# A change to a kernel

A Trainium2 kernel in Tile for eight cores. Each change is traced through the code before it is run; then its result is given, and at the end why.

## The inputs

From the reference program:

~~~python
kernel_name = 'mk_seq_preln_d2_jaxref_r8_ab8d63'
~~~

The reference program's inputs, by name, type and shape, before any split over the cores:

~~~text
L0_attn_x: bfloat16 [1, 1024, 256]
L0_attn_Wq: bfloat16 [256, 256]
L0_attn_Wk: bfloat16 [256, 256]
L0_attn_Wv: bfloat16 [256, 256]
L0_attn_Wo: bfloat16 [256, 256]
L0_ffn_w_gate_up: bfloat16 [2048, 256]
L0_ffn_w_down: bfloat16 [256, 1024]
L1_attn_wq: bfloat16 [256, 2048]
L1_attn_wk: bfloat16 [256, 512]
L1_attn_wv: bfloat16 [256, 512]
L1_attn_wo: bfloat16 [2048, 256]
L1_ffn_w_fc: bfloat16 [1024, 256]
L1_ffn_w_proj: bfloat16 [256, 1024]
~~~

## The kernel

This version passes the check below.

~~~python
from contextlib import ExitStack
import numpy as np
import ml_dtypes
from concourse import mybir
import concourse.bass as bass
ACT = mybir.ActivationFunctionType
ALU = mybir.AluOpType
AX = mybir.AxisListType
BF = mybir.dt.bfloat16
F32 = mybir.dt.float32
G = [list(range(8))]
ALL = ("core_a", "core_b", "hbm")
def input_shard_spec():
    return {
        "L0_attn_x": (None, ALL, None),
        "L0_ffn_w_gate_up": (ALL, None),
        "L0_ffn_w_down": (None, ALL),
        "L1_attn_wq": (None, ALL),
        "L1_attn_wk": (None, ALL),
        "L1_attn_wv": (None, ALL),
        "L1_ffn_w_fc": (ALL, None),
        "L1_ffn_w_proj": (None, ALL),
    }
def _bf(a):
    return np.ascontiguousarray(np.asarray(a, np.float32).astype(ml_dtypes.bfloat16))
def _tables():
    t = np.arange(1024, dtype=np.float32)
    fr = (np.float32(10000.0) ** (-np.arange(0, 64, 2, dtype=np.float32) / np.float32(64))).astype(np.float32)
    th = np.outer(fr, t).astype(np.float32)
    cos, sin = np.cos(th), np.sin(th)
    cos2, sin2 = np.repeat(cos, 2, 0), np.stack([-sin, sin], 1).reshape(64, 1024)
    cosT = np.concatenate([cos2] * 2, 0)
    sinT = np.concatenate([sin2] * 2, 0)
    kT = np.concatenate([cos2, sin2], 0)
    return cosT, sinT, kT
def kernel(tc, ins, outs):
    nc = tc.nc
    out = outs[0]
    V, S, P, T, SP = nc.vector, nc.scalar, nc.gpsimd, nc.tensor, nc.sync
    E = mybir.EngineType
    cos_np, sin_np, ktab_np = _tables()
    tabs_d = nc.inline_tensor(_bf(np.stack([cos_np, sin_np, ktab_np], 1)), name="ropetab")
    consts_np = np.zeros((128, 384), np.float32)
    consts_np[:, 0:128] = np.eye(128)
    consts_np[:, 128:256] = np.triu(np.ones((128, 128)))
    pp = np.arange(128) % 64
    consts_np[:, 256:384] = pp[:, None] == pp[None, :]
    consts_d = nc.inline_tensor(_bf(consts_np), name="constsb")
    with tc.sbuf_pool(name="w", bufs=1) as wp, tc.sbuf_pool(name="rot", bufs=3) as rp, \
         tc.psum_pool(name="psS", bufs=2) as pS, ExitStack() as banks, \
         tc.manual_schedule(engines={E.PE, E.Activation, E.DVE, E.Pool, E.SP}), ExitStack() as stack:
        def psS(cols=1024, dt=F32):
            return pS.tile([128, cols], dt, name="s", tag="s")
        small = {}
        def split(b, o):
            banks.close()
            for nm, bufs in (("b", b), ("o", o)):
                small[nm] = banks.enter_context(tc.psum_pool(name=f"ps{nm}{b}", bufs=bufs, reuse_waits="tile"))
        split(2, 2)
        def psB(cols=512, dt=F32):
            return small["b"].tile([128, cols], dt, name="b", tag="b")
        def psO(cols=512, dt=F32):
            return small["o"].tile([128, cols], dt, name="o", tag="o")
        def sb(shape, nm, dt=BF):
            return wp.tile(shape, dt, name=nm)
        xs = sb([128, 256], "xs")
        cst = sb([128, 384], "cst")
        wgu, wdn = sb([128, 2, 256], "wgu"), sb([128, 2, 128], "wdn")
        wfc, wpj = sb([128, 256], "wfc"), sb([128, 2, 128], "wpj")
        wq0, wk0, wv0, wo0 = (sb([128, 2, 256], n) for n in ("wq0", "wk0", "wv0", "wo0"))
        wq1, wk1, wv1 = sb([128, 2, 256], "wq1"), sb([128, 2, 64], "wk1"), sb([128, 2, 64], "wv1")
        tabs, wo1 = sb([128, 3, 1024], "tabs"), sb([128, 16, 257], "wo1")
        r2 = lambda n: ins[n].rearrange("(t p) f -> p t f", p=128)
        ident, tri, sel = cst[:, 0:128], cst[:, 128:256], cst[:, 256:384]
        xall, w0a = sb([128, 8, 256], "xall"), sb([128, 8, 772], "w0a")
        xT, w1a = sb([128, 8, 2, 128], "xT"), sb([128, 8, 512], "w1a")
        oT, oa = sb([128, 8, 256], "oT"), sb([128, 8, 256], "oa")
        oka, okb = sb([128, 8, 2], "oka"), sb([128, 2], "okb")
        oT2, oa2 = sb([128, 8, 256], "oT2"), sb([128, 8, 256], "oa2")
        SP.dma_start(out=xs[:], in_=ins["L0_attn_x"][0])
        SP.dma_start(out=cst[:], in_=consts_d[:, :])
        SP.dma_start(out=wgu[:], in_=r2("L0_ffn_w_gate_up"))
        SP.dma_start(out=wdn[:], in_=r2("L0_ffn_w_down"))
        SP.dma_start(out=wfc[:], in_=ins["L1_ffn_w_fc"][:, :])
        SP.dma_start(out=wpj[:], in_=r2("L1_ffn_w_proj"))
        SP.dma_start(out=wk0[:], in_=r2("L0_attn_Wk"))
        SP.dma_start(out=wq0[:], in_=r2("L0_attn_Wq"))
        S.preload_act_table_set("natural_log_exp_and_others")
        e5, e6 = sb([128, 1], "e5", F32), sb([128, 1], "e6", F32)
        onesf = sb([128, 128], "onesf", F32)
        clc = sb([128, 2], "clc", F32)
        CL = float((128.0 - 1e-6) / 128.0)
        junk = sb([128, 512], "junk")
        vS = sb([128, 8, 65], "vS")
        V.memset(junk[:], 0.25)
        V.memset(e5[:], 1e-5)
        V.memset(e6[:], 1e-6)
        V.memset(onesf[:], 1.0)
        V.memset(clc[:, 0:1], CL)
        V.memset(clc[:, 1:2], -CL)
        def warm(n, mk=psS):
            d = mk()
            for _ in range(n):
                T.matmul(d[:, 0:512], lhsT=junk[:, 0:128], rhs=junk[:], start=True, stop=True)
        def stats(src, nm):
            st = sb([128, 6], "st" + nm, F32)
            mv = sb([128, 2], "mv" + nm, F32)
            V.bn_stats(st[:], src)
            V.bn_aggr(mv[:], st[:])
            return mv
        def rstd(var, eps, nm):
            rs = sb([128, 1], "rs" + nm, F32)
            S.activation(rs[:], var, ACT.Ln, bias=eps[:])
            S.activation(rs[:], rs[:], ACT.Exp, scale=-0.5)
            return rs
        def norm(src, nm, eps, want=False):
            mv = stats(src, nm)
            rs = rstd(mv[:, 1:2], eps, nm)
            y = sb([128, 256], "y" + nm)
            V.tensor_scalar(y[:], src, mv[:, 0:1], rs[:], ALU.subtract, ALU.mult)
            return (y, mv) if want else y
        def transp2(src, mk):
            pt = mk(256, BF)
            for i in range(2):
                T.transpose(pt[:, i * 128:(i + 1) * 128], src[:, i * 128:(i + 1) * 128], ident)
            return pt
        two = lambda ap: ap.rearrange("p (n f) -> p n f", n=2)
        warm(7)
        xn = norm(xs[:], "1", e5)
        w0m = sb([128, 772], "w0m")
        gs = sb([128, 2], "gs", F32)
        pw = psB(768, BF)
        for o in range(2):
            for k in range(2):
                T.transpose(pw[:, k * 256 + o * 128:k * 256 + o * 128 + 128], wgu[:, o, k * 128:(k + 1) * 128], ident)
        for k in range(2):
            T.transpose(pw[:, 512 + k * 128:640 + k * 128], wdn[:, k, :], ident)
        S.copy(w0m[:, 0:768], pw[:])
        V.tensor_reduce(gs[:, 0:1], wfc[:], axis=AX.X, op=ALU.add, apply_absolute_value=True)
        V.tensor_reduce(gs[:, 1:2], wpj[:], axis=AX.XY, op=ALU.add, apply_absolute_value=True)
        V.tensor_copy(w0m[:, 768:770], gs[:])
        V.tensor_tensor(w0m[:, 770:772], gs[:], w0m[:, 768:770], ALU.subtract)
        cc = stack.enter_context(tc.collective(replica_groups=G, shared_outs=[xall[:], w0a[:], xT[:], w1a[:], oT[:], oa[:], oka[:], oT2[:], oa2[:]], sems=9))
        sx, sw0, sxT, sw1, soT, soa, sok, soT2, soa2 = cc.sems
        def send(dst, src, sem, repeat):
            return cc.remote_dma_broadcast_einops(dst, src, remote_sem=sem, repeat=repeat)
        n1 = send(xall[:], xn[:], sx, "R p f -> S p R f")
        n2 = send(w0a[:], w0m[:], sw0, "R p f -> S p R f")
        P.memset(vS[:], 1.0)
        onesb, mh = sb([128, 128], "onesb"), sb([128, 1], "mh", F32)
        P.memset(onesb[:], 1.0)
        P.memset(mh[:], -0.5)
        P.memset(okb[:], 1.0)
        cc.wait_inc(sx, n1, acquire=[xall[:]])
        V.memset(wv0[:, 0, 0:1], 0.0)
        SP.dma_start(out=wv0[:], in_=r2("L0_attn_Wv"))
        SP.dma_start(out=wo0[:], in_=r2("L0_attn_Wo"))
        pt = transp2(xn[:], psO)
        xnT = sb([128, 2, 128], "xnT")
        S.copy(xnT[:], two(pt[:]))
        pw2 = psB(512, BF)
        for k in range(2):
            T.transpose(pw2[:, k * 128:(k + 1) * 128], wfc[:, k * 128:(k + 1) * 128], ident)
            T.transpose(pw2[:, 256 + k * 128:384 + k * 128], wpj[:, k, :], ident)
        wT1 = sb([128, 512], "wT1")
        S.copy(wT1[:], pw2[:])
        warm(6)
        Gh, Gl, Th, Tl = (sb([128, 2, 256], n) for n in ("Gh", "Gl", "Th", "Tl"))
        for m in range(2):
            g_ = psB(256)
            for r in range(8):
                T.matmul(g_[:], lhsT=xall[:, r, m * 128:(m + 1) * 128], rhs=xall[:, r, :], start=r == 0, stop=r == 7)
            S.copy(Gh[:, m, :], g_[:])
            V.tensor_tensor(Gl[:, m, :], g_[:], Gh[:, m, :], ALU.subtract)
        sc0 = float(1.0 / np.sqrt(8.0))
        warm(1)
        ts = [psO(256), psO(256)]
        n = 0
        for src in (Gh, Gl):
            for k in range(2):
                for m in range(2):
                    T.matmul(ts[m][:], lhsT=src[:, k, m * 128:(m + 1) * 128], rhs=wk0[:, k, :], start=n == 0, stop=n == 3)
                n += 1
        for m in range(2):
            S.activation(Th[:, m, :], ts[m][:], ACT.Copy, scale=-sc0)
            V.scalar_tensor_tensor(Tl[:, m, :], ts[m][:], -sc0, Th[:, m, :], ALU.mult, ALU.subtract)
        warm(1)
        ss = [psB(256), psB(256)]
        n = 0
        for src in (Th, Tl):
            for k in range(2):
                for m in range(2):
                    T.matmul(ss[m][:], lhsT=wq0[:, k, m * 128:(m + 1) * 128], rhs=src[:, k, :], start=n == 0, stop=n == 3)
                n += 1
        pv = psO(256)
        for f in range(2):
            for k in range(2):
                T.matmul(pv[:, f * 128:(f + 1) * 128], lhsT=wv0[:, k, f * 128:(f + 1) * 128], rhs=xnT[:, k, :], start=k == 0, stop=k == 1)
        vT = sb([128, 2, 128], "vT")
        A, wos, B = (sb([128, 2, 256], n) for n in ("A", "wos", "B"))
        mn, sm, rsm = (sb([128, 2], n, F32) for n in ("mn", "sm", "rsm"))
        for m in range(2):
            V.tensor_reduce(mn[:, m:m + 1], ss[m][:], axis=AX.X, op=ALU.min)
        for m in range(2):
            S.activation(A[:, m, :], ss[m][:], ACT.Exp, bias=mn[:, m:m + 1], scale=-1.0, accum_out=sm[:, m:m + 1])
        S.copy(vT[:], two(pv[:]))
        for m in range(2):
            V.reciprocal(rsm[:, m:m + 1], sm[:, m:m + 1])
            V.tensor_scalar(wos[:, m, :], wo0[:, m, :], rsm[:, m:m + 1], None, ALU.mult)
        warm(4)
        bs = [psB(256), psB(256)]
        for k in range(2):
            for m in range(2):
                T.matmul(bs[m][:], lhsT=A[:, k, m * 128:(m + 1) * 128], rhs=wos[:, k, :], start=k == 0, stop=k == 1)
        S.copy(B[:, 0, :], bs[0][:])
        V.tensor_copy(B[:, 1, :], bs[1][:])
        warm(1)
        p_ = psO(256)
        for k in range(2):
            T.matmul(p_[:], lhsT=vT[:, k, :], rhs=B[:, k, :], start=k == 0, stop=k == 1)
        x1 = sb([128, 256], "x1", F32)
        V.tensor_tensor(x1[:], p_[:], xs[:], ALU.add)
        SP.dma_start(out=wq1[:], in_=r2("L1_attn_wq"))
        SP.dma_start(out=wk1[:], in_=r2("L1_attn_wk"))
        SP.dma_start(out=wv1[:], in_=r2("L1_attn_wv"))
        SP.dma_start(out=tabs[:], in_=tabs_d[:, :, :])
        SP.dma_start(out=wo1[:, :, 0:256], in_=r2("L1_attn_wo"))
        cc.wait_inc(sw0, n2, acquire=[w0a[:]])
        gsum, gam, thr, nthr = (sb([128, 2], n, F32) for n in ("gsum", "gam", "thr", "nthr"))
        x1n = norm(x1[:], "2", e5)
        S.preload_act_table_set("silu_and_others")
        warm(8)
        pt = transp2(x1n[:], psO)
        x1T = sb([128, 2, 128], "x1T")
        V.tensor_copy(x1T[:], two(pt[:]))
        V.tensor_reduce(gsum[:], w0a[:, :, 768:772].rearrange("p r (h t) -> p t r h", h=2), axis=AX.XY, op=ALU.add)
        t3_ = [psS(), psS()]
        gb = [t[:, 0:256] for t in t3_] + [psB(256)[:], psO(256)[:]]
        ub = [t[:, 512:768] for t in t3_] + [psB(256)[:], psO(256)[:]]
        def gu(dst, t, j):
            for k in range(2):
                T.matmul(dst[:, j * 128:(j + 1) * 128], lhsT=w0a[:, t // 2, k * 256 + (t % 2) * 128:k * 256 + (t % 2) * 128 + 128],
                         rhs=x1T[:, k, :], start=k == 0, stop=k == 1)
        sg, h0 = sb([128, 1024], "sg"), sb([128, 1024], "h0")
        for hf in range(4):
            for j in range(2):
                gu(gb[hf], 2 * hf + j, j)
            for j in range(2):
                gu(ub[hf], 8 + 2 * hf + j, j)
            sl = slice(hf * 256, hf * 256 + 256)
            S.activation(sg[:, sl], gb[hf], ACT.Silu)
            V.tensor_tensor(h0[:, sl], ub[hf], sg[:, sl], ALU.mult)
        S.preload_act_table_set("natural_log_exp_and_others")
        pg = psB(2)
        T.matmul(pg[:], lhsT=onesf[:], rhs=gsum[:], start=True, stop=True)
        p_ = psS()[:, 0:256]
        for i in range(8):
            T.matmul(p_, lhsT=h0[:, i * 128:(i + 1) * 128], rhs=w0a[:, i, 512:768], start=i == 0, stop=i == 7)
        V.tensor_scalar(gam[:], pg[:], 1.0 / (1024 * 256), None, ALU.mult)
        V.tensor_scalar(thr[:], gam[:], 1e-6, 0.5, ALU.add, ALU.mult)
        gi2 = sb([128, 2], "gi2", F32)
        V.tensor_tensor(gi2[:], gam[:], gam[:], ALU.mult)
        V.reciprocal(gi2[:], gi2[:])
        V.tensor_scalar(nthr[:], thr[:], -1.0, None, ALU.mult)
        x2 = sb([128, 256], "x2", F32)
        V.tensor_tensor(x2[:], p_, x1[:], ALU.add)
        x2n, mv3 = norm(x2[:], "3", e5, True)
        warm(8)
        pt = transp2(x2n[:], psO)
        x2T = sb([128, 2, 128], "x2T")
        V.tensor_copy(x2T[:], two(pt[:]))
        warm(9)
        w1m, lt = sb([128, 512], "w1m"), sb([128, 512], "lt")
        for i in range(2):
            sl = slice(i * 256, i * 256 + 256)
            V.tensor_scalar(lt[:, sl], wT1[:, sl], nthr[:, i:i + 1], None, ALU.is_lt)
            V.scalar_tensor_tensor(w1m[:, sl], wT1[:, sl], thr[:, i:i + 1], lt[:, sl], ALU.is_gt, ALU.subtract)
        wqi = [sb([128, 2, 4, 32, 2], f"wqi{v}") for v in range(2)]
        wqv = wq1[:].rearrange("p k (h a j) -> p k h a j", h=4, a=2)
        wkd = sb([128, 2, 2, 32, 2], "wkd")
        for v in range(2):
            for a in range(2):
                for k in range(2):
                    P.tensor_copy(wqi[v][:, k, :, :, a], wqv[:, k, :, a ^ v, :])
                P.tensor_copy(wkd[:, :, v, :, a], wk1[:, :, (a ^ v) * 32:(a ^ v) * 32 + 32])
        f1, f2 = sb([128, 16, 128], "f1", F32), sb([128, 16, 64], "f2", F32)
        P.tensor_tensor(f1[:], wo1[:, :, 0:128], wo1[:, :, 128:256], ALU.add)
        P.tensor_tensor(f2[:], f1[:, :, 0:64], f1[:, :, 64:128], ALU.add)
        n3 = send(xT[:], x2T[:], sxT, "R p k f -> S p R k f")
        n4 = send(w1a[:], w1m[:], sw1, "R p f -> S p R f")
        cc.wait_inc(sxT, n3, acquire=[xT[:]])
        x2c = sb([128, 256], "x2c", F32)
        ws = sb([128, 16], "ws", F32)
        qT = sb([128, 4, 2, 256], "qT")
        kT = sb([128, 1024], "kT")
        aT = sb([128, 8, 2, 128], "aT")
        wq_f = [w[:].rearrange("p k (m h) j a -> p k m (h j a)", m=2) for w in wqi]
        def kmm(dst, c):
            for k in range(2):
                T.matmul(dst, lhsT=wkd[:, k].rearrange("p v j a -> p (v j a)"), rhs=xT[:, 2 * c:2 * c + 2, k, :], start=k == 0, stop=k == 1)
        t3 = {}
        def kmul(src, c):
            t3[c] = rp.tile([128, 256], BF, name="t3", tag="t3", bufs=4)
            V.tensor_tensor(t3[c][:], src, tabs[:, 2, c * 256:(c + 1) * 256], ALU.mult)
        def kfin(c, copy, mk=psB, pre=None):
            if pre:
                pre()
            kd = mk(256)
            T.matmul(kd[:], lhsT=sel, rhs=t3[c][:], start=True, stop=True)
            copy(kT[:, c * 256:(c + 1) * 256], kd[:])
        tq = {}
        def qmm(dst, c, v):
            for m in range(2):
                for k in range(2):
                    T.matmul(dst[:, m * 256:(m + 1) * 256], lhsT=wq_f[v][:, k, m, :], rhs=xT[:, 2 * c:2 * c + 2, k, :], start=k == 0, stop=k == 1)
        tq3 = sb([128, 2, 2, 256], "tq3")
        def qtile(dst, j, v):
            for m in range(2):
                for k in range(2):
                    T.matmul(dst[:, m * 128:(m + 1) * 128], lhsT=wq_f[v][:, k, m, :], rhs=xT[:, j, k, :], start=k == 0, stop=k == 1)
        def qtmul(src, j, v):
            q0 = 128 * (j % 2)
            V.tensor_tensor(tq3[:, v, :, q0:q0 + 128], two(src), tabs[:, v, j * 128:(j + 1) * 128].unsqueeze(1).to_broadcast([128, 2, 128]), ALU.mult)
        def qmul(src, c, v):
            tq[v] = rp.tile([128, 2, 256], BF, name=f"t{v}", tag=f"t{v}")
            V.tensor_tensor(tq[v][:], two(src), tabs[:, v, c * 256:(c + 1) * 256].unsqueeze(1).to_broadcast([128, 2, 256]), ALU.mult)
        qc, qw = sb([128, 3, 2, 256], "qc"), sb([128, 3, 2, 256], "qw")
        qp = {}
        def qhalf(c, m):
            if m == 0:
                qp[c] = psB()
            for k in range(2):
                T.matmul(qp[c][:, m * 256:(m + 1) * 256], lhsT=wq_f[0][:, k, m, :], rhs=xT[:, 2 * c:2 * c + 2, k, :], start=k == 0, stop=k == 1)
            if m == 1:
                V.tensor_copy(qc[:, c], two(qp[c][:]))
                qswap(c, c + 1)
        def qswap(c0, c1):
            for a in range(2):
                SP.dma_start(out=qw[bass.ds(a, 64, step=2), c0:c1], in_=qc[bass.ds(1 - a, 64, step=2), c0:c1])
        tr = {}
        def qrope(c, v):
            tr[c, v] = rp.tile([128, 2, 256], BF, name=f"t{v}", tag=f"t{v}")
            V.tensor_tensor(tr[c, v][:], (qc, qw)[v][:, c], tabs[:, v, c * 256:(c + 1) * 256].unsqueeze(1).to_broadcast([128, 2, 256]), ALU.mult)
            if v:
                V.tensor_tensor(qT[:, c], tr[c, 0][:], tr[c, 1][:], ALU.add)
        def vmm(v_, r0, r1):
            for r in range(r0, r1):
                for k in range(2):
                    T.matmul(v_[:, r * 64:(r + 1) * 64], lhsT=xT[:, r, k, :], rhs=wv1[:, k, :], start=k == 0, stop=k == 1)
        sc1 = 0.125
        full = lambda c, kt: [(2 * c, kt), (2 * c + 1, kt)]
        steps = [[(6, 0), (6, 1)], [(7, 0), (7, 1)]] + [full(3, kt) for kt in range(2, 7)] + [[(7, 7), (3, 3)]] + [full(1, kt) for kt in range(3)]
        steps += [full(0, 0), [(1, 1), (5, 5)], full(2, 4)] + [full(2, kt) for kt in range(2)] + [[(4, 2), (4, 3)], [(5, 2)], [(5, 3)]]
        left = {j: j + 1 for j in range(8)}
        pool_masks = {(3, 3), (2, 2), (5, 5), (4, 4)}
        o_t = {}
        def scores(n):
            st = steps[n]
            sp = psS()
            s4 = sp[:].rearrange("p (g m f) -> p g m f", g=2, m=2)
            whole = len(st) == 2 and st[0][1] == st[1][1] and st[1][0] == st[0][0] + 1
            w = 128 * len(st)
            for i, (j, kt) in enumerate(st[:1] if whole else st):
                c, q0, n_ = j // 2, 128 * (j % 2), 256 if whole else 128
                parts = [tq3[:, 0], tq3[:, 1]] if n < 2 else [qT[:, c]]
                for v, src in enumerate(parts):
                    for g in range(2):
                        T.matmul(s4[:, g, :, 128 * i:128 * i + n_], lhsT=kT[64 * g:64 * g + 64, kt * 128:(kt + 1) * 128],
                                 rhs=src[64 * g:64 * g + 64, :, q0:q0 + n_], start=v == 0, stop=v == len(parts) - 1)
            pt = rp.tile([128, 2, 2, 256], BF, name="pt", tag="pt", bufs=8)
            S.activation(pt[:, :, :, 0:w], s4[:, :, :, 0:w], ACT.Exp, scale=sc1)
            return pt
        def mask(n, pt):
            for i, (j, kt) in enumerate(steps[n]):
                if j == kt:
                    dg = pt[:, :, :, 128 * i:128 * i + 128].rearrange("p g m f -> p (g m) f")
                    (P if (j, kt) in pool_masks else V).tensor_tensor(dg, dg, tri.unsqueeze(1).to_broadcast([128, 4, 128]), ALU.mult)
        pend = []
        def flush(mk=None, copy=None):
            _, j, an = pend.pop(0)
            tp = (mk or psB)(256, BF)
            for m in range(2):
                T.transpose(tp[:, m * 128:(m + 1) * 128], an[:, 128 * m:128 * m + 128], ident)
            (copy or V.tensor_copy)(aT[:, j], two(tp[:, 0:256]))
        def pvmm(n, pt, it):
            for i, (j, kt) in enumerate(steps[n]):
                first = left[j] == j + 1
                left[j] -= 1
                if first:
                    o_t[j] = psO(260)
                o3 = o_t[j][:].rearrange("p (h f) -> p h f", h=4)
                for g in range(2):
                    for m in range(2):
                        T.matmul(o3[:, 2 * m + g, :], lhsT=pt[:, g, m, i * 128:i * 128 + 128], rhs=vS[:, kt, :],
                                 start=first and g == 0 and m == 0, stop=left[j] == 0, skip_group_check=True)
                if left[j] == 0:
                    an = rp.tile([128, 256], BF, name="an", tag="an", bufs=4)
                    rec = rp.tile([128, 4], F32, name="rec", tag="rec")
                    V.reciprocal(rec[:], o3[:, :, 64])
                    V.tensor_tensor(an[:].rearrange("p (h f) -> p h f", h=4), o3[:, :, 0:64], rec[:].unsqueeze(2).to_broadcast([128, 4, 64]), ALU.mult)
                    pend.append((it, j, an))
        sqk, sqq = sb([128, 1024], "sqk"), sb([128, 4, 2, 256], "sqq")
        nmx, okv, okf = sb([128, 2], "nmx"), sb([1, 4], "okv", F32), sb([1, 1], "okf", mybir.dt.int32)
        def sq_k(sl):
            P.tensor_tensor(sqk[:, sl], kT[:, sl], kT[:, sl], ALU.mult)
        def sq_q(c):
            P.tensor_tensor(sqq[:, c], qT[:, c], qT[:, c], ALU.mult)
        def norms():
            pn = psB(16)
            for i in range(8):
                for m in range(2):
                    T.matmul(pn[:, i:i + 1], lhsT=sqq[:, i // 2, m, 128 * (i % 2):128 * (i % 2) + 128], rhs=onesb[:, 0:1], start=m == 0, stop=m == 1)
            for i in range(8):
                T.matmul(pn[:, 8 + i:9 + i], lhsT=sqk[:, 128 * i:128 * i + 128], rhs=onesb[:, 0:1], start=True, stop=True)
            V.tensor_reduce(nmx[:], pn[:].rearrange("p (a b) -> p a b", a=2), axis=AX.X, op=ALU.max)
        def bound():
            pb = psB(256, BF)
            for i in range(2):
                T.transpose(pb[0:1, 128 * i:128 * i + 128], nmx[:, i:i + 1], ident)
            V.tensor_reduce(okv[:, 0:2], pb[0:1].rearrange("p (a b) -> p a b", a=2), axis=AX.X, op=ALU.max)
            V.tensor_tensor(okv[:, 2:3], okv[:, 0:1], okv[:, 1:2], ALU.mult)
            V.tensor_scalar(okb[0:1, 0:1], okv[:, 2:3], float(2 * (8 * 60.0) ** 2), None, ALU.is_le)
        def safe_attention():
            ptr = psB(128, BF)
            T.transpose(ptr[:], tri, ident)
            negm = sb([128, 128], "negm", F32)
            V.tensor_scalar(negm[:], ptr[:], 1.0, 1e30, ALU.subtract, ALU.mult)
            fmx, fex, fpt = sb([128, 2], "fmx", F32), sb([128, 1024], "fex"), sb([128, 1024], "fpt")
            frc, fan = sb([128, 4], "frc", F32), sb([128, 256], "fan")
            S.preload_act_table_set("natural_log_exp_and_others")
            for j in range(8):
                w = 128 * (j + 1)
                o = psO(260)
                o3 = o[:].rearrange("p (h f) -> p h f", h=4)
                for h in range(4):
                    m, g = h // 2, h % 2
                    sp = psS()
                    for a in range(0, w, 512):
                        b = min(w, a + 512)
                        T.matmul(sp[:, a:b], lhsT=qT[64 * g:64 * g + 64, j // 2, m, 128 * (j % 2):128 * (j % 2) + 128],
                                 rhs=kT[64 * g:64 * g + 64, a:b], start=True, stop=True)
                    V.tensor_tensor(sp[:, w - 128:w], sp[:, w - 128:w], negm[:], ALU.add)
                    V.tensor_reduce(fmx[:, 0:1], sp[:, 0:w], axis=AX.X, op=ALU.max)
                    V.tensor_scalar(fmx[:, 1:2], fmx[:, 0:1], -sc1, None, ALU.mult)
                    S.activation(fex[:, 0:w], sp[:, 0:w], ACT.Exp, bias=fmx[:, 1:2], scale=sc1)
                    pb = psB(1024, BF)
                    for kt in range(j + 1):
                        T.transpose(pb[:, 128 * kt:128 * kt + 128], fex[:, 128 * kt:128 * kt + 128], ident)
                    V.tensor_copy(fpt[:, 0:w], pb[:, 0:w])
                    for kt in range(j + 1):
                        T.matmul(o3[:, h, :], lhsT=fpt[:, 128 * kt:128 * kt + 128], rhs=vS[:, kt, :],
                                 start=h == 0 and kt == 0, stop=h == 3 and kt == j, skip_group_check=True)
                V.reciprocal(frc[:], o3[:, :, 64])
                V.tensor_tensor(fan[:].rearrange("p (h f) -> p h f", h=4), o3[:, :, 0:64], frc[:].unsqueeze(2).to_broadcast([128, 4, 64]), ALU.mult)
                tp = psB(256, BF)
                for m in range(2):
                    T.transpose(tp[:, m * 128:(m + 1) * 128], fan[:, 128 * m:128 * m + 128], ident)
                V.tensor_copy(aT[:, j], two(tp[:]))
        split(1, 3)
        k0, q6 = psB(256), [psO(256), psO(256)]
        q7 = psO()
        kmm(k0[:], 0)
        for v in range(2):
            qtile(q6[v][:], 6, v)
        qtile(q7[:, 0:256], 7, 0)
        kmul(k0[:], 0)
        for v in range(2):
            qtmul(q6[v][:], 6, v)
        kfin(0, S.copy)
        qtile(q7[:, 256:512], 7, 1)
        k12 = psO()
        kmm(k12[:, 0:256], 1)
        for v in range(2):
            qtmul(q7[:, 256 * v:256 * v + 256], 7, v)
        pts = {n: scores(n) for n in range(2)}
        kmul(k12[:, 0:256], 1)
        V.tensor_tensor(qT[:, 3], tq3[:, 0], tq3[:, 1], ALU.add)
        kfin(1, V.tensor_copy, psO)
        kmm(k12[:, 256:512], 2)
        kmul(k12[:, 256:512], 2)
        for m in range(2):
            qhalf(1, m)
        def k3():
            k3_ = psO(256)
            kmm(k3_[:], 3)
            kmul(k3_[:], 3)
        vt = []
        def vmm_():
            vt.append(psO())
            vmm(vt[0], 0, 4)
        def vcopy():
            V.tensor_copy(vS[:, :, 0:64], vt[0][:].rearrange("p (r f) -> p r f", r=8))
        side = {0: lambda: (kfin(2, V.tensor_copy, psO), k3(), sq_q(3)),
                1: lambda: (vmm_(), qrope(1, 0)),
                2: lambda: (kfin(3, V.tensor_copy, psO), sq_k(slice(0, 768)), qhalf(0, 0), qhalf(0, 1)),
                3: lambda: (vmm(vt[0], 4, 8), qrope(1, 1), vcopy()), 4: lambda: sq_q(1),
                5: lambda: V.tensor_scalar(x2c[:], x2[:], mv3[:, 0:1], None, ALU.subtract),
                6: lambda: qrope(0, 0), 7: lambda: (sq_k(slice(768, 1024)), qrope(2, 0), qrope(0, 1)),
                8: lambda: sq_q(0), 14: lambda: sq_q(2)}
        N = len(steps)
        done = 0
        for n in range(N):
            if n + 2 < N:
                pts[n + 2] = scores(n + 2)
            mask(n, pts[n])
            if n == 4:
                for m in range(2):
                    qhalf(2, m)
            if n == 9:
                qrope(2, 1)
            while done <= n - (5 if n < 6 else 4 if n < 8 else 3 if n < 10 else 2 if n < N - 4 else 1):
                pvmm(done, pts.pop(done), n)
                done += 1
            if n in side:
                side[n]()
            if pend and pend[0][0] < n - 1 and n < N - 2:
                flush()
        pvmm(N - 1, pts[N - 1], N)
        for mk in (psB, psO, psS):
            if len(pend) > 1:
                flush(mk, S.copy)
        flush(psS)
        split(2, 2)
        V.tensor_reduce(ws[:], f2[:], axis=AX.X, op=ALU.add)
        V.tensor_scalar(wo1[:, :, 256], ws[:], 1.0 / 256, None, ALU.mult)
        rsW = sb([128, 256], "rsW", F32)
        def tail(oT_, oa_, soT_, soa_, again):
            S.preload_act_table_set("gelu_and_others")
            if not again:
                cc.wait_inc(sw1, n4, acquire=[w1a[:]])
            n5 = cc.remote_dma_broadcast_einops(oT_[:], aT[:].rearrange("p s m f -> p s (m f)"), remote_sem=soT_, rearrange="R p S f -> S p R f")
            cc.wait_inc(soT_, n5, acquire=[oT_[:]])
            if not again:
                norms()
                pr = psB(256)
                for i in range(8):
                    T.matmul(pr[:], lhsT=onesb[:], rhs=w1a[:, i, 256:512], start=i == 0, stop=i == 7)
                V.tensor_copy(rsW[:], pr[:])
                warm(3)
            p_ = psO(257)
            for t in range(16):
                T.matmul(p_[:], lhsT=oT_[:, t // 2, (t % 2) * 128:(t % 2) * 128 + 128], rhs=wo1[:, t, :], start=t == 0, stop=t == 15)
            pm = sb([128, 1], "pm", F32)
            y4, z4 = sb([128, 256], "y4"), sb([128, 256], "z4")
            g4, cp4, sl4 = sb([128, 1], "g4", F32), sb([128, 2], "cp4", F32), sb([128, 1], "sl4", F32)
            V.tensor_copy(pm[:], p_[:, 256:257])
            V.scalar_tensor_tensor(y4[:], p_[:, 0:256], pm[:], x2c[:], ALU.subtract, ALU.add)
            V.tensor_reduce(g4[:], y4[:], axis=AX.X, op=ALU.max, apply_absolute_value=True)
            V.tensor_scalar(cp4[:], clc[:], g4[:], None, ALU.mult)
            V.tensor_scalar(z4[:], y4[:], cp4[:, 0:1], cp4[:, 1:2], ALU.min, ALU.max)
            mv4 = stats(y4[:], "4")
            x3 = sb([128, 256], "x3", F32)
            ve4 = sb([128, 1], "ve4", F32)
            V.tensor_scalar(ve4[:], mv4[:, 1:2], 1e-6, gi2[:, 0:1], ALU.add, ALU.mult)
            V.tensor_tensor(x3[:], p_[:, 0:256], x2[:], ALU.add)
            P.tensor_tensor(sl4[:], ve4[:], mh[:], ALU.pow)
            if not again:
                bound()
                n7 = send(oka[:], okb[:], sok, "R p f -> S p R f")
                cc.wait_inc(sok, n7, acquire=[oka[:]])
            warm(5)
            pt = transp2(z4[:], psB)
            z4T = sb([128, 2, 128], "z4T")
            S.copy(z4T[:], two(pt[:]))
            ph = [psO(), psB()]
            for n in range(2):
                for k in range(2):
                    T.matmul(ph[n][:], lhsT=z4T[:, k, :], rhs=w1a[:, 4 * n:4 * n + 4, k * 128:(k + 1) * 128], start=k == 0, stop=k == 1)
            hg, z5, d5, q5 = sb([128, 1024], "hg"), sb([128, 1024], "z5"), sb([128, 512], "d5"), sb([128, 1024], "q5")
            su, sq = sb([128, 2], "su", F32), sb([128, 2], "sq", F32)
            mx, sgn, g5, hl = sb([128, 4], "mx", F32), sb([128, 4], "sgn", F32), sb([128, 1], "g5", F32), sb([128, 2], "hl", F32)
            mean = sb([128, 1], "mean", F32)
            V.memset(sgn[:, 0:2], -1.0)
            V.memset(sgn[:, 2:4], 1.0)
            h512 = [slice(0, 512), slice(512, 1024)]
            for n in range(2):
                S.activation(hg[:, h512[n]], ph[n][:], ACT.Gelu, scale=sl4[:], accum_out=su[:, n:n + 1])
            for n in range(2):
                S.activation(q5[:, h512[n]], hg[:, h512[n]], ACT.Square, accum_out=sq[:, n:n + 1])
            V.tensor_scalar(d5[:], hg[:, 0:512], 1.0, -3e38, ALU.mult, ALU.max, accum_out=mx[:, 0:1])
            V.tensor_scalar(d5[:], hg[:, 0:512], -1.0, -3e38, ALU.mult, ALU.max, accum_out=mx[:, 2:3])
            V.tensor_scalar(d5[:], hg[:, 512:1024], 1.0, -3e38, ALU.mult, ALU.max, accum_out=mx[:, 1:2])
            V.tensor_scalar(mean[:], su[:, 0:1], su[:, 1:2], 1.0 / 1024, ALU.add, ALU.mult)
            V.tensor_scalar(d5[:], hg[:, 512:1024], -1.0, -3e38, ALU.mult, ALU.max, accum_out=mx[:, 3:4])
            V.scalar_tensor_tensor(mx[:], sgn[:], mean[:], mx[:], ALU.mult, ALU.add)
            V.tensor_reduce(g5[:], mx[:], axis=AX.X, op=ALU.max)
            V.tensor_scalar(hl[:], clc[:], g5[:], mean[:], ALU.mult, ALU.add)
            if not again:
                V.tensor_reduce(okf[:], oka[0:1, :, 0], axis=AX.X, op=ALU.min)
            for n in range(4):
                sl = slice(256 * n, 256 * n + 256)
                V.tensor_scalar(z5[:, sl], hg[:, sl], hl[:, 0:1], hl[:, 1:2], ALU.min, ALU.max)
            va, m2 = sb([128, 1], "va", F32), sb([128, 1], "m2", F32)
            sl5, mn5 = sb([128, 1], "sl5", F32), sb([128, 1], "mn5", F32)
            P.tensor_tensor(m2[:], mean[:], mean[:], ALU.mult)
            P.tensor_scalar(va[:], sq[:, 0:1], sq[:, 1:2], 1.0 / 1024, ALU.add, ALU.mult)
            P.tensor_tensor(va[:], va[:], m2[:], ALU.subtract)
            P.tensor_scalar(va[:], va[:], 1e-6, gi2[:, 1:2], ALU.add, ALU.mult)
            P.tensor_tensor(sl5[:], va[:], mh[:], ALU.pow)
            P.tensor_scalar(mn5[:], mean[:], sl5[:], -1.0, ALU.mult, ALU.mult)
            z5T = sb([128, 8, 128], "z5T")
            warm(9)
            x3b = sb([128, 256], "x3b", F32)
            mk = [psO, psB, psO, psB]
            ce = [S.copy, S.copy, V.tensor_copy, S.copy]
            p_ = psS()[:, 0:256]
            def proj(i0, i1):
                for i in range(i0, i1):
                    T.matmul(p_, lhsT=z5T[:, i, :], rhs=w1a[:, i, 256:512], start=i == 0, stop=i == 7)
            for n in range(4):
                pt = transp2(z5[:, 256 * n:256 * n + 256], mk[n])
                ce[n](z5T[:, 2 * n:2 * n + 2, :], two(pt[:]))
                if n == 2:
                    proj(0, 2)
            V.scalar_tensor_tensor(x3b[:], rsW[:], mn5[:], x3[:], ALU.mult, ALU.add)
            proj(2, 8)
            ob = sb([128, 256], "ob")
            V.scalar_tensor_tensor(ob[:], p_, sl5[:], x3b[:], ALU.mult, ALU.add)
            n6 = send(oa_[:], ob[:], soa_, "R p f -> S p R f")
            cc.wait_inc(soa_, n6, acquire=[oa_[:]])
            SP.dma_start(out=out[0].rearrange("(r p) f -> p r f", r=8), in_=oa_[:])
        tail(oT, oa, soT, soa, False)
        bounded = nc.values_load(okf[0:1, 0:1], engines=[E.PE, E.Activation, E.DVE, E.Pool, E.SP], min_val=0, max_val=1)
        with tc.If(bounded < 1, preferred_fallthrough_block=False):
            safe_attention()
            tail(oT2, oa2, soT2, soa2, True)
~~~

## The check

Each version is built for the chip and then run in the instruction-level simulator with its race detector on. The run must end, and the outputs must be finite and agree with the reference within bounds. A version can fail by a data race, a semaphore race, a deadlock, NaN or inf, wrong values, a read of memory that it has not written, or a refusal by the build. The simulator fills memory that was never written with NaN and refuses most reads of bytes that still belong to an earlier tile. Tile gives a tile its slot at its first write; tiles of one tag take their slots in the order in which the code first writes them, while other ready work may be reordered; a deadlock over slots is found when the kernel is built. The race detector takes semaphore waits and drains, with what follows from them, as order. Queue order serves between TensorE's matmuls and transposes, except in the row-tile case below; on another engine it does not order a compute instruction's write after an earlier compute instruction's read, whatever the distance. It also counts as data races, when nothing orders them, two engines on one PSUM bank and 32-partition quadrant, reads included; two matmuls from different row tiles of one tiling mode into one bank and quadrant; and two Pool instructions in which different Q7 cores both read or both write the same 16 partitions, the cores being counted from each operand's start partition. A wait on an engine's compute instruction covers its earlier compute instructions. Most reads of SBUF or PSUM bytes last written under another tensor's name are refused, padding included.

## Change 1, to the kernel above

~~~diff
--- before.py
+++ after.py
@@ -349,10 +349,10 @@
                     T.matmul(v_[:, r * 64:(r + 1) * 64], lhsT=xT[:, r, k, :], rhs=wv1[:, k, :], start=k == 0, stop=k == 1)
         sc1 = 0.125
         full = lambda c, kt: [(2 * c, kt), (2 * c + 1, kt)]
-        steps = [[(6, 0), (6, 1)], [(7, 0), (7, 1)]] + [full(3, kt) for kt in range(2, 7)] + [[(7, 7), (3, 3)]] + [full(1, kt) for kt in range(3)]
-        steps += [full(0, 0), [(1, 1), (5, 5)], full(2, 4)] + [full(2, kt) for kt in range(2)] + [[(4, 2), (4, 3)], [(5, 2)], [(5, 3)]]
+        steps = [[(6, 0), (6, 1)], [(7, 0), (7, 1)]] + [full(3, kt) for kt in range(2, 7)] + [[(7, 7), (1, 1)], full(0, 0)] + [full(1, kt) for kt in range(3)]
+        steps += [[(3, 3), (5, 5)], full(2, 4)] + [full(2, kt) for kt in range(2)] + [[(4, 2), (4, 3)], [(5, 2)], [(5, 3)]]
         left = {j: j + 1 for j in range(8)}
-        pool_masks = {(3, 3), (2, 2), (5, 5), (4, 4)}
+        pool_masks = {(2, 2), (5, 5), (4, 4)}
         o_t = {}
         def scores(n):
             st = steps[n]
@@ -479,7 +479,7 @@
         kmm(k12[:, 256:512], 2)
         kmul(k12[:, 256:512], 2)
         for m in range(2):
-            qhalf(1, m)
+            qhalf(0, m)
         def k3():
             k3_ = psO(256)
             kmm(k3_[:], 3)
@@ -491,32 +491,33 @@
         def vcopy():
             V.tensor_copy(vS[:, :, 0:64], vt[0][:].rearrange("p (r f) -> p r f", r=8))
         side = {0: lambda: (kfin(2, V.tensor_copy, psO), k3(), sq_q(3)),
-                1: lambda: (vmm_(), qrope(1, 0)),
-                2: lambda: (kfin(3, V.tensor_copy, psO), sq_k(slice(0, 768)), qhalf(0, 0), qhalf(0, 1)),
-                3: lambda: (vmm(vt[0], 4, 8), qrope(1, 1), vcopy()), 4: lambda: sq_q(1),
+                1: lambda: (vmm_(), qrope(0, 0)),
+                2: lambda: (kfin(3, V.tensor_copy, psO), sq_k(slice(0, 768)), qhalf(1, 0), qhalf(1, 1)),
+                3: lambda: (vmm(vt[0], 4, 8), qrope(0, 1), vcopy()), 4: lambda: sq_q(0),
                 5: lambda: V.tensor_scalar(x2c[:], x2[:], mv3[:, 0:1], None, ALU.subtract),
-                6: lambda: qrope(0, 0), 7: lambda: (sq_k(slice(768, 1024)), qrope(2, 0), qrope(0, 1)),
-                8: lambda: sq_q(0), 14: lambda: sq_q(2)}
+                6: lambda: qrope(1, 0), 7: lambda: (sq_k(slice(768, 1024)), qrope(2, 0), qrope(1, 1)),
+                8: lambda: sq_q(1), 14: lambda: sq_q(2)}
         N = len(steps)
         done = 0
         for n in range(N):
             if n + 2 < N:
                 pts[n + 2] = scores(n + 2)
             mask(n, pts[n])
+            if n == N - 1 and len(pend) > 1:
+                flush(psB, S.copy)
             if n == 4:
                 for m in range(2):
                     qhalf(2, m)
             if n == 9:
                 qrope(2, 1)
-            while done <= n - (5 if n < 6 else 4 if n < 8 else 3 if n < 10 else 2 if n < N - 4 else 1):
+            while done <= n - (5 if n < 6 else 4 if n < 8 else 3 if n < 10 else 2 if n < N - 4 else 1 if n < N - 3 else 0):
                 pvmm(done, pts.pop(done), n)
                 done += 1
             if n in side:
                 side[n]()
-            if pend and pend[0][0] < n - 1 and n < N - 2:
+            if pend and pend[0][0] < n - 1 and n < N - 4:
                 flush()
-        pvmm(N - 1, pts[N - 1], N)
-        for mk in (psB, psO, psS):
+        for mk in (psO, psB, psS):
             if len(pend) > 1:
                 flush(mk, S.copy)
         flush(psS)
~~~

### Trace

1. The diff, hunk by hunk.
- `steps`: index 7 becomes `[(7, 7), (1, 1)]`, 8 becomes `full(0, 0)`, 9 to 11 become `full(1, 0..2)`, and 12 becomes `[(3, 3), (5, 5)]`. It touches `pt`, `o_t` and the `qT`/`kT` reads.
- `pool_masks`: `(3, 3)` moves from Pool to Vector.
- Before the loop: `qhalf(1, m)` becomes `qhalf(0, m)`, touching `psB`, `qc` and `qw`.
- `side`: columns 0 and 1 swap in entries 1, 2, 3, 4, 6, 7 and 8 (`t0`/`t1` tags, `qT`, `sqq`).
- Loop: there is an early `flush(psB, S.copy)` at n = N-1, a lag of 0 from n = N-3, and a flush limit of N-4.
- After the loop: `pvmm(N - 1, ...)` goes, and the flush order becomes psO, psB, psS.

2. Step list. Indices 0 and 1 are the two opening pairs. `full(3, kt) for kt in range(2, 7)` takes 2 to 6, and 7 to 12 are as above. Then 13 is `full(2, 4)`, 14 and 15 are `full(2, 0)` and `full(2, 1)`, 16 is `[(4, 2), (4, 3)]`, 17 is `[(5, 2)]`, 18 is `[(5, 3)]`. N = 19, as before. Does every row tile still get j+1 key tiles? j=0: step 8. j=1: 7, 8. j=2: 9, 10, 11. j=3: 9, 10, 11, 12. j=4: 13, 14, 15, and twice in 16. j=5: 12, 13, 14, 15, 17, 18. j=6: 0 twice, then 2 to 6. j=7: 1 twice, then 2 to 7. All counts agree with `left`.

3. The `pvmm` schedule by hand. The lag is 5 for n<6, 4 for 6 and 7, 3 for 8 and 9, 2 for 10 to 14, 1 for 15, 0 for 16 to 18.
- n=5 runs 0; n=6 runs 1 and 2; n=7 runs 3; n=8 runs 4 and 5; n=9 runs 6.
- n=10 runs 7 and 8; n=11 to 14 run 9, 10, 11, 12.
- n=15 runs 13 and 14; n=16 runs 15 and 16; n=17 runs 17; n=18 runs 18.

So the removed trailing call is replaced by the n=18 trip. Each `mask(n, ...)` comes before its `pvmm`, also at lag 0.

4. Can `an` (bufs=4) run out while `pend` is full? At n=9 j=6 closes; at n=10 j=7, 0 and 1 close, so four are held. Flushes: j=6 at n=11, j=7 at n=12, j=0 at n=13, j=1 at n=14. j=2 closes at n=13 into the slot freed at n=11, j=3 at n=14 into the slot freed at n=12, j=4 at n=16, j=5 at n=18. No `an` waits on a later flush. At n=18 `pend` holds j=2, 3, 4, so j=2 is flushed early. After the loop psO takes j=3, psB takes j=4 and `flush(psS)` takes j=5. All eight `aT` rows are written.

5. Do the three `o` banks suffice? o6 and o7 are open from n=5 and n=6. In `pvmm(7)` the entry `(7, 7)` closes j=7 before `(1, 1)` opens j=1. `pvmm(8)` opens o0 after o6 was read at n=9, then closes o0 and o1. `pvmm(9)` opens o2 and o3. `pvmm(12)` closes j=3 and opens o5, and `pvmm(13)` opens o4 after j=2 closed. The final psO flush takes the bank of o3. At most three are held, and every release lies earlier in the code. The slot suspicion closes.

6. `pt` has bufs=8. `scores(8)` at n=6 reuses the slot of pt 0, consumed at n=5. `scores(9)` at n=7 reuses the slot of pt 1, consumed at n=6. Later lags only shrink, so this closes.

7. Which `qT` columns does each `scores` call read, and are they written by then? The loop opens with `pts[n + 2] = scores(n + 2)`, and `side[n]()` comes later in the same trip. For steps from 2 on, `parts` is `[qT[:, c]]`.
- `scores(2)` to `scores(6)` read c=3, written before the loop by `V.tensor_tensor(qT[:, 3], ...)`.
- `scores(7)` runs at n=5 and reads c=3 and c=0. Column 0 is written in `qrope(0, 1)` at side 3, so it is ready.
- `scores(8)` runs at n=6 and reads c=0, which is ready.
- `scores(9)` runs at n=7 and is `full(1, 0)`: c=1, `whole` is true, and it reads `src[64 * g:64 * g + 64, :, 0:256]` of `qT[:, 1]`.

8. Who writes `qT[:, 1]`? The only general writer is `V.tensor_tensor(qT[:, c], tr[c, 0][:], tr[c, 1][:], ALU.add)` inside `qrope(c, 1)`. For c=1 that is `qrope(1, 1)`, now in side entry 7: `(sq_k(slice(768, 1024)), qrope(2, 0), qrope(1, 1))`. That entry runs at the end of trip n=7, after `scores(9)` at its start. The old code had `full(0, 0)` at index 11, read at n=9 after side 7, and `full(1, 0)` at index 8, read at n=6 after side 3. The new first use of the late column by `scores` is two trips earlier than the old one.

9. Could the dependency tracking turn the order round? It follows the order of the code, so the matmul precedes the add and the pair becomes a write after a read. The block is under `tc.manual_schedule` for all five engines. No earlier instruction fills `qT`: there is no memset of it, and `qT[:, 3]` and `qT[:, 0]` cover other bytes. Hence the PE reads 512 bf16 elements per partition that nothing has written. `scores(10)` and `scores(11)` run at n=8 and n=9, after the write.

10. The remaining places. `qrope(2, 1)` at n=9 precedes `scores(12)` at n=10. `sq_q(0)` at side 4 follows side 3, and `sq_q(1)` at side 8 follows side 7. `qhalf(1, ...)` at side 2 precedes `qrope(1, 0)` at side 6. The mask `(3, 3)` on Vector works on SBUF, which is legal there.

11. Forecast: slot counts and flushes hold. On every schedule that keeps the code's order, `scores(9)` reads `qT[:, 1]` before its first write, so the simulator should meet unwritten memory at that matmul. NaN in the exponentials would only follow from it.

Verdict before the run: it reads memory that it has not written, or goes out of bounds (chance of passing: 3 in 100).

### Result

The version read memory that it had not written, or went out of bounds.

~~~text
concourse.bass_interp.WorkerFailure: Worker process crashed during simulation: 1 (exit code 1), 2 (exit code 1), 3 (exit code 1), 4 (exit code 1), 5 (exit code 1), 6 (exit code 1), 7 (exit code 1), 8 (exit code 1)
Worker 1 raised RuntimeError: Attempt to read data for sbuf tensor qT_483 (id: 86) accessed memory that's uninitialized
(The other workers' errors are in this exception's `raised`, and on stderr.)
~~~

## Trying a fix

Steps 7 to 9 found this: the message's `qT_483` is `qT`, whose column 1 `scores(9)` reads at n=7 before `qrope(1, 1)` in side entry 7 writes it. That write must move to entry 6, behind `qrope(1, 0)`. Other columns precede their readers.

~~~diff
--- before.py
+++ after.py
@@ -496,5 +496,5 @@
                 3: lambda: (vmm(vt[0], 4, 8), qrope(0, 1), vcopy()), 4: lambda: sq_q(0),
                 5: lambda: V.tensor_scalar(x2c[:], x2[:], mv3[:, 0:1], None, ALU.subtract),
-                6: lambda: qrope(1, 0), 7: lambda: (sq_k(slice(768, 1024)), qrope(2, 0), qrope(1, 1)),
+                6: lambda: (qrope(1, 0), qrope(1, 1)), 7: lambda: (sq_k(slice(768, 1024)), qrope(2, 0)),
                 8: lambda: sq_q(1), 14: lambda: sq_q(2)}
         N = len(steps)
~~~

Column 1 is written at the end of trip 6, before `scores(9)` in trip 7. Its swap into `qw` is issued at side 2. Tags `t0` and `t1` still take three tiles each for three slots, in unchanged order, so no slot wait is added. The `pt`, `an` and `o` counts recount as safe. The remaining risk is a fault in the flushes or the lag of 0 that the crash hid. Chance of passing: 90 in 100.

The patched version passed the check.

The pass confirms the ordering fault and that the hidden flushes and lag of 0 hold with it; nothing was run on a chip. The patch cures the fault and keeps the whole change, giving up only that `qrope(1, 1)` came after trip 7's mask, `pvmm(3)`, `sq_k(slice(768, 1024))` and `qrope(2, 0)`. "must move to entry 6" is too strong: both `qrope(1, ...)` calls in entry 5, also behind the swap and ahead of `scores(9)`, would give the same order.

## Why change 1 failed

Tile takes dependencies in code order, so a read placed before a tile's first write does not wait for it. Before the change column 1 was written at n=3 and first read by `scores` at n=5, for `(3, 3)` at index 7; column 0 was written at n=7 and first read by `scores` at n=9.

By the code's order, a chip would feed whatever bytes lie there into the scores of row tiles 2 and 3, and the results would be wrong (not run).

The trace in hindsight. The forecast was right, and steps 7 and 8 decided it. Recounted, the step list, the key-tile totals, the `pvmm` trips and the four held `an` tiles agree with the code.

The failing run came through the build, where a deadlock over slots is found, which agrees with the slot counts of steps 4 to 6; what lies after the read was not simulated there. The patched version keeps the new `steps`, lags and flushes, and its pass covers that stretch too.

To carry over. When a schedule list is reordered under a look-ahead such as `scores(n + 2)`, compare for each column the trip that first reads it with the trip and place in the trip where it is written.
